# A change to a kernel

A Trainium2 kernel in raw Bass. Each change is traced through the code before it is run; then its result is given, and at the end why.

## The inputs

The reference program's inputs, by name, type and shape:

~~~text
x: float32 [8, 128, 512]
itok_B_0_7: int32 [8]
condB_scale: float32 [8]
itok_Bx4096x4096_0_255: int32 [8, 512, 512]
condB_wscale: float32 [8]
itok_Bx4096_0_255: int32 [8, 512]
condB_bscale: float32 [8]
_lenS: int32 [8]
L0_cond_W: float32 [512, 512]
L0_cond_Wr: float32 [8, 512]
L0_cond_A: float32 [8, 16, 512]
L0_cond_B: float32 [8, 512, 16]
L1_cond_weight: float32 [512, 512]
L1_cond_bias: float32 [512]
~~~

## The kernel

This version passes the check below. Lines that stand in the diff are not repeated here, as marked.

~~~python
import concourse.bass as bass
from concourse import mybir
from contextlib import ExitStack
P = 128
BATCH = 8
SEQ = 128
D = 512
E = 8
R = 16
NW = 8
TOP_K = 2
LANG_BIAS = 5.0
SCALING = 2.0
KC = D // P
TOK = BATCH * SEQ
HALVES = 2
TH = TOK // HALVES
TILES = TOK // P
# ... lines 19 to 30 stand in the diff
    ACT = mybir.ActivationFunctionType
    AX = mybir.AxisListType
    ctx = ExitStack()
    with ctx:
        def sb(name, shape, dt=fp32):
            return ctx.enter_context(nc.sbuf_tensor(name, shape, dt))
        def sem(name):
            return ctx.enter_context(nc.semaphore(name))
        res = sb("res", [P, HALVES, KC, TH])
        act_hi = sb("act_hi", [P, 3, KC, TH], f32r)
        act_lo = sb("act_lo", [P, 3, KC, TH], f32r)
        Y_SLOT = [2, 0]
        w0 = sb("w0", [P, KC, D])
# ... lines 44 to 66 stand in the diff
        shift = sb("shift", [P, 1])
        bprod = sb("bprod", [P, KC, NW])
        bsum = sb("bsum", [P, KC])
# ... lines 70 to 75 stand in the diff
        gap = sb("gap", [P, TILES])
        eg = sb("eg", [P, TILES])
        den = sb("den", [P, TILES])
        rden = sb("rden", [P, TILES])
        wts = sb("wts", [P, TILES, TOP_K])
# ... lines 81 to 113 stand in the diff
        gap_s = sem("gap_s")
# ... lines 115 to 150 stand in the diff
            sp.wait_ge(out_stored, 16 * HALVES * KC)
        @block.gpsimd
        def _(pool):
            nc.gpsimd.memset(ident[:, :], 0.0).then_inc(ident0, 1)
            nc.gpsimd.iota(lane[:, :, :], pattern=[[0, TOP_K], [1, E]], base=0, channel_multiplier=0,
                           allow_small_or_imprecise_dtypes=True).then_inc(lane_s, 1)
# ... lines 157 to 167 stand in the diff
                nc.gpsimd.tensor_tensor(act_lo[:, Y_SLOT[h], m, :], res[:, h, m, :],
                                        act_hi[:, Y_SLOT[h], m, :].bitcast(fp32),
# ... lines 170 to 199 stand in the diff
            def split_y(n):
# ... lines 201 to 230 stand in the diff
            def link(ins):
# ... lines 232 to 290 stand in the diff
                                        ALU.subtract).then_inc(hgT_lo_s, 1)
            def add_residual(n):
                h, m = n // KC, n % KC
# ... lines 294 to 335 stand in the diff
                nc.vector.scalar_tensor_tensor(res[:, h, o, :], bank[L1_BANK[h][o]][:, :], b1[:, o:o + 1],
                                               res[:, h, o, :], ALU.add, ALU.add).then_inc(out_s, 1)
        @block.tensor
        def _(pe):
            def mm3(dst, w_hi, w_lo, a_hi, a_lo, first, last):
                nc.tensor.matmul(dst, w_hi, a_hi, start=first, stop=False)
                nc.tensor.matmul(dst, w_hi, a_lo, start=False, stop=False)
                return nc.tensor.matmul(dst, w_lo, a_hi, start=False, stop=last)
            def l0_step(h, m, k):
                mm3(bank[L0_BANK[h][m]][:, :], w0_hi[:, k, m * P:(m + 1) * P], w0_lo[:, k, m * P:(m + 1) * P],
                    act_hi[:, h, k, :], act_lo[:, h, k, :], k == 0, False)
# ... lines 347 to 424 stand in the diff
    import concourse.bacc as bacc
    from concourse import mybir as mb
# ... lines 427 to 432 stand in the diff
    arrays = {
        "x_t": x.reshape(HALVES, TH, KC, P).transpose(3, 0, 2, 1),
# ... lines 435 to 446 stand in the diff
    for name in arrays:
        arrays[name] = np.ascontiguousarray(arrays[name])
        a = arrays[name]
        args.append(nc.dram_tensor(name, a.shape, mb.dt.from_np(a.dtype), kind="ExternalInput").ap())
    out = nc.dram_tensor("out_t", (P, HALVES, KC, TH), mb.dt.float32, kind="ExternalOutput").ap()
    cond_resid_kernel(nc, *args, out)
    r = run_bass_kernel_spmd(nc, [arrays], core_ids=[0])
    out_t = r.results[0]["out_t"]
    return out_t.transpose(1, 3, 2, 0).reshape(BATCH, SEQ, D)
~~~

## The check

Each version is built for the chip and then run in the instruction-level simulator with its race detector on. The run must end, and the outputs must be finite and agree with the reference within bounds. A version can fail by a data race, a semaphore race, a deadlock, NaN or inf, wrong values, a read of memory that it has not written, or a refusal by the build. The simulator fills memory that was never written with NaN and refuses most reads of bytes that still belong to an earlier tile.

## Change 1, to the kernel above

~~~diff
--- before.py
+++ after.py
@@ -19,12 +19,17 @@
 TPH = TILES // HALVES
 ER = E * R
 AG = ER + E
-PAIRS = TILES // 2
-WQ_SLOTS = 3
+PAIRS = KC // 2
+PD = 2 * D
+QUADS = NW // 2
+WQ_PIECES = PAIRS * QUADS
+WQ_SLOTS = 6
 H_BANKS = 3
-def cond_resid_kernel(nc, x_t, w0_t, ag_t, b_er, w1_t, wq_t, bias_t, bq_t, floats, ints, out_t):
+WARM = 9
+def cond_resid_kernel(nc, x_t, w0_t, ag_t, b_er, w1_t, wq_t, small_f, small_i, out_t):
     fp32 = mybir.dt.float32
     f32r = mybir.dt.float32r
+    bf16 = mybir.dt.bfloat16
     i32 = mybir.dt.int32
     u32 = mybir.dt.uint32
     ALU = mybir.AluOpType
@@ -44,23 +49,26 @@
         w0_hi = sb("w0_hi", [P, KC, D], f32r)
         w0_lo = sb("w0_lo", [P, KC, D], f32r)
         ag = sb("ag", [P, KC, AG])
-        ag_hi = sb("ag_hi", [P, KC, AG], f32r)
-        ag_lo = sb("ag_lo", [P, KC, AG], f32r)
+        ag_hl = sb("ag_hl", [P, KC, 2, AG], f32r)
         be = sb("be", [P, D])
         be_hi = sb("be_hi", [P, D], f32r)
         be_lo = sb("be_lo", [P, D], f32r)
-        w1 = sb("w1", [P, KC, D])
-        w1_hi = sb("w1_hi", [P, KC, D], f32r)
-        w1_lo = sb("w1_lo", [P, KC, D], f32r)
-        wq = sb("wq", [P, WQ_SLOTS, NW, D], i32)
-        hx = sb("hx", [P, TILES, AG])
+        w1 = sb("w1", [P, PAIRS, PD])
+        w1_hi = sb("w1_hi", [P, PAIRS, PD], f32r)
+        w1_lo = sb("w1_lo", [P, PAIRS, PD], f32r)
+        wq = sb("wq", [P, WQ_SLOTS, 2, PD], i32)
+        wqf = wq[:, :, :, :].bitcast(fp32)
+        hx = sb("hx", [P, TILES, 2, AG])
         hg = sb("hg", [P, TILES, ER])
         hgT_hi = sb("hgT_hi", [P, HALVES, TH], f32r)
         hgT_lo = sb("hgT_lo", [P, HALVES, TH], f32r)
-        fl = sb("fl", [P, 3, NW])
-        it = sb("it", [P, 2, NW], i32)
-        bias_o = sb("bias_o", [P, KC])
-        bq = sb("bq", [P, KC, NW], i32)
+        sf = sb("sf", [P, 3 * NW + KC])
+        scale, wscale, bscale = (sf[:, i * NW:(i + 1) * NW] for i in range(3))
+        bias_o = sf[:, 3 * NW:3 * NW + KC]
+        si = sb("si", [P, 2 * NW + KC * NW], i32)
+        expert = si[:, 0:NW]
+        length = si[:, NW:2 * NW]
+        bq = si[:, 2 * NW:2 * NW + KC * NW].rearrange("p (k i) -> p k i", k=KC)
         wcoef = sb("wcoef", [P, NW])
         bcoef = sb("bcoef", [P, NW])
         slen = sb("slen", [P, NW])
@@ -70,6 +78,7 @@
         b1 = sb("b1", [P, KC])
         lane = sb("lane", [P, TOP_K, E])
         lbias = sb("lbias", [P, TILES, E])
+        lg0 = sb("lg0", [P, TILES, E])
         lg = sb("lg", [P, TILES, E])
         top = sb("top", [P, TILES, 8])
         topi = sb("topi", [P, TILES, 8], u32)
@@ -81,33 +90,36 @@
         hot = sb("hot", [P, TILES, TOP_K, E])
         gates = sb("gates", [P, TILES, E])
         ident = sb("ident", [P, P])
+        zeros = sb("zeros", [P, TH], bf16)
+        tab = sb("tab", [P, 1])
         bank = [ctx.enter_context(nc.psum_tensor(f"bank{i}", [P, TH], fp32)) for i in range(8)]
-        L0_BANK = [[0, 1, 2, 3], [5, 6, 0, 1]]
-        H_BANK = [4 + p % H_BANKS for p in range(PAIRS)]
+        L0_BANK = [[0, 1, 2, 3], [6, 4, 5, 0]]
+        H_BANK = [4 + n % H_BANKS for n in range(TILES)]
         T_BANK = 7
-        L1_BANK = [[2, 3, 4, 7], [5, 6, 0, 1]]
+        L1_BANK = [[1, 2, 3, 7], [6, 4, 5, 0]]
         x_in = [[sem(f"x_in{h}{k}") for k in range(KC)] for h in range(HALVES)]
         w0_in = [sem(f"w0_in{k}") for k in range(KC)]
         ag_in = sem("ag_in")
         be_in = sem("be_in")
-        w1_in = sem("w1_in")
-        wq_in = [[sem(f"wq_in{k}{j}") for j in range(2)] for k in range(KC)]
-        fl_in = sem("fl_in")
-        it_in = sem("it_in")
-        bias_in = sem("bias_in")
-        bq_in = sem("bq_in")
+        w1_in = [sem(f"w1_in{q}") for q in range(PAIRS)]
+        wq_in = [sem(f"wq_in{j}") for j in range(WQ_PIECES)]
+        sf_in = sem("sf_in")
+        si_in = sem("si_in")
         out_stored = sem("out_stored")
         x_hi = sem("x_hi")
-        w0_hi_s = sem("w0_hi_s")
         ag_hi_s = sem("ag_hi_s")
         be_hi_s = sem("be_hi_s")
         w1_shifted = sem("w1_shifted")
         w1_hi_s = sem("w1_hi_s")
         hx_out = sem("hx_out")
+        wq_scaled = sem("wq_scaled")
         eg_s = sem("eg_s")
         hgT_hi_s = sem("hgT_hi_s")
         y_hi = sem("y_hi")
+        zeros_s = sem("zeros_s")
+        w0_hi_s = sem("w0_hi_s")
         w0_lo_s = sem("w0_lo_s")
+        x1_lo = sem("x1_lo")
         ag_lo_s = sem("ag_lo_s")
         be_lo_s = sem("be_lo_s")
         shift_s = sem("shift_s")
@@ -115,36 +127,51 @@
         hg_s = sem("hg_s")
         hgT_lo_s = sem("hgT_lo_s")
         y_s = sem("y_s")
-        dw_s = sem("dw_s")
+        dw_i = sem("dw_i")
         w1_lo_s = sem("w1_lo_s")
         out_s = sem("out_s")
         dve_step = sem("dve_step")
-        x_lo = sem("x_lo")
+        x0_lo = sem("x0_lo")
         y_lo = sem("y_lo")
         lane_s = sem("lane_s")
         ident0 = sem("ident0")
         ident_s = sem("ident_s")
-        pair_mm = sem("pair_mm")
+        hsum_s = sem("hsum_s")
+        pool_sum = sem("pool_sum")
+        tile_mm = sem("tile_mm")
         l0_mm = sem("l0_mm")
         hgT_mm = sem("hgT_mm")
         l1_mm = sem("l1_mm")
+        POOL_DELTAS = [2, 3, 4, 5]
+        def delta(q, i):
+            return (q * QUADS + i // 2) % WQ_SLOTS, i % 2
+        ADDS = [2, 5, 5, 4] + [5 + 2 * (j + 1) for j in range(QUADS)]
+        DW_DONE = [5, 5 + NW]
         block = ctx.enter_context(nc.Block())
         @block.sync
         def _(sp):
+            def load_wq(j):
+                if j >= WQ_SLOTS:
+                    sp.wait_ge(dw_i, ADDS[j - WQ_SLOTS])
+                q, d = j // QUADS, 2 * (j % QUADS)
+                sp.dma_start(wq[:, j % WQ_SLOTS, :, :], wq_t[:, q, d:d + 2, :]).then_inc(wq_in[j], 16)
             for k in range(KC):
                 sp.dma_start(res[:, 0, k, :], x_t[:, 0, k, :]).then_inc(x_in[0][k], 16)
                 sp.dma_start(w0[:, k, :], w0_t[:, k, :]).then_inc(w0_in[k], 16)
             sp.dma_start(ag[:, :, :], ag_t).then_inc(ag_in, 16)
+            sp.dma_start(sf[:, :], small_f).then_inc(sf_in, 16)
+            sp.dma_start(si[:, :], small_i).then_inc(si_in, 16)
+            sp.dma_start(w1[:, 0, :], w1_t[:, 0, :]).then_inc(w1_in[0], 16)
+            load_wq(0)
             for k in range(KC):
                 sp.dma_start(res[:, 1, k, :], x_t[:, 1, k, :]).then_inc(x_in[1][k], 16)
+            load_wq(1)
             sp.dma_start(be[:, :], b_er).then_inc(be_in, 16)
-            sp.dma_start(w1[:, :, :], w1_t).then_inc(w1_in, 16)
-            for k in range(KC):
-                if k >= WQ_SLOTS:
-                    sp.wait_ge(dw_s, k - WQ_SLOTS + 1)
-                for j in range(2):
-                    sp.dma_start(wq[:, k % WQ_SLOTS, 4 * j:4 * j + 4, :],
-                                 wq_t[:, k, 4 * j:4 * j + 4, :]).then_inc(wq_in[k][j], 16)
+            load_wq(2)
+            load_wq(3)
+            sp.dma_start(w1[:, 1, :], w1_t[:, 1, :]).then_inc(w1_in[1], 16)
+            for j in range(QUADS, WQ_PIECES):
+                load_wq(j)
             for n in range(HALVES * KC):
                 sp.wait_ge(out_s, n + 1)
                 sp.dma_start(out_t[:, n // KC, n % KC, :], res[:, n // KC, n % KC, :]).then_inc(out_stored, 16)
@@ -157,11 +184,28 @@
             pool.wait_ge(ident0, 1)
             nc.gpsimd.affine_select(out=ident[:, :], in_=ident[:, :], compare_op=ALU.not_equal, fill=1.0,
                                     base=0, pattern=[[-1, P]], channel_multiplier=1).then_inc(ident_s, 1)
-            for n in range(HALVES * KC):
-                h, k = n // KC, n % KC
-                pool.wait_ge(x_hi, n + 1)
-                nc.gpsimd.tensor_tensor(act_lo[:, h, k, :], res[:, h, k, :], act_hi[:, h, k, :].bitcast(fp32),
-                                        ALU.subtract).then_inc(x_lo, 1)
+            for k in range(KC):
+                pool.wait_ge(x_hi, k + 1)
+                nc.gpsimd.tensor_tensor(act_lo[:, 0, k, :], res[:, 0, k, :], act_hi[:, 0, k, :].bitcast(fp32),
+                                        ALU.subtract).then_inc(x0_lo, 1)
+            def sum_halves(h):
+                ts = slice(h * TPH, (h + 1) * TPH)
+                pool.wait_ge(hx_out, TPH * (h + 1))
+                nc.gpsimd.tensor_tensor(hg[:, ts, :], hx[:, ts, 0, 0:ER], hx[:, ts, 1, 0:ER],
+                                        ALU.add).then_inc(hsum_s, 1)
+            def sum_deltas(n):
+                i0, i1 = POOL_DELTAS[0], POOL_DELTAS[n + 1]
+                (s0, d0), (s1, d1) = delta(0, i0), delta(0, i1)
+                pool.wait_ge(wq_scaled, n + 2)
+                if n:
+                    pool.wait_ge(pool_sum, n)
+                nc.gpsimd.tensor_tensor(wqf[:, s0, d0, :], wqf[:, s0, d0, :], wqf[:, s1, d1, :],
+                                        ALU.add).then_inc(pool_sum, 1)
+            sum_halves(0)
+            sum_deltas(0)
+            sum_halves(1)
+            sum_deltas(1)
+            sum_deltas(2)
             for n in range(HALVES * KC):
                 h, m = n // KC, n % KC
                 pool.wait_ge(y_hi, n + 1)
@@ -170,30 +214,25 @@
                                         ALU.subtract).then_inc(y_lo, 1)
         @block.scalar
         def _(act):
-            act.dma_start(fl[:, :, :], floats.partition_broadcast(P)).then_inc(fl_in, 16)
-            act.dma_start(it[:, :, :], ints.partition_broadcast(P)).then_inc(it_in, 16)
-            act.dma_start(bias_o[:, :], bias_t).then_inc(bias_in, 16)
-            act.dma_start(bq[:, :, :], bq_t).then_inc(bq_in, 16)
-            for k in range(KC):
-                act.wait_ge(x_in[0][k], 16)
-                nc.scalar.copy(act_hi[:, 0, k, :], res[:, 0, k, :]).then_inc(x_hi, 1)
-                act.wait_ge(w0_in[k], 16)
-                nc.scalar.copy(w0_hi[:, k, :], w0[:, k, :]).then_inc(w0_hi_s, 1)
-            act.wait_ge(ag_in, 16)
-            nc.scalar.copy(ag_hi[:, :, :], ag[:, :, :]).then_inc(ag_hi_s, 1)
-            for k in range(KC):
-                act.wait_ge(x_in[1][k], 16)
-                nc.scalar.copy(act_hi[:, 1, k, :], res[:, 1, k, :]).then_inc(x_hi, 1)
-            act.wait_ge(be_in, 16)
-            nc.scalar.copy(be_hi[:, :], be[:, :]).then_inc(be_hi_s, 1)
-            def evacuate_pair(p):
-                act.wait_ge(pair_mm, p + 1)
-                nc.scalar.copy(hx[:, 2 * p:2 * p + 2, :],
-                               bank[H_BANK[p]][:, 0:2 * AG].rearrange("p (t c) -> p t c", t=2)).then_inc(hx_out, 1)
-            def exp_gap(h):
-                act.wait_ge(gap_s, h + 1)
-                nc.scalar.activation(eg[:, h * TPH:(h + 1) * TPH], gap[:, h * TPH:(h + 1) * TPH],
-                                     ACT.Exp).then_inc(eg_s, 1)
+            act.wait_ge(zeros_s, 1)
+            nc.scalar.activation(tab[:, :], zeros[:, 0:1], ACT.Exp)
+            def split_x(h, k):
+                act.wait_ge(x_in[h][k], 16)
+                nc.scalar.copy(act_hi[:, h, k, :], res[:, h, k, :]).then_inc(x_hi, 1)
+            def evacuate(n):
+                act.wait_ge(tile_mm, n + 1)
+                nc.scalar.copy(hx[:, n, :, :],
+                               bank[H_BANK[n]][:, 0:2 * AG].rearrange("p (t c) -> p t c", t=2)).then_inc(hx_out, 1)
+            def shift_w1(q):
+                act.wait_ge(w1_in[q], 16)
+                act.wait_ge(shift_s, 1)
+                nc.scalar.activation(w1[:, q, :], w1[:, q, :], ACT.Identity,
+                                     bias=shift[:, 0:1]).then_inc(w1_shifted, 1)
+            def scale_delta(i):
+                s, d = delta(0, i)
+                act.wait_ge(wq_in[i // 2], 16)
+                nc.scalar.activation(wqf[:, s, d, :], wq[:, s, d, :], ACT.Copy,
+                                     scale=wcoef[:, i:i + 1]).then_inc(wq_scaled, 1)
             def split_hgT(h):
                 act.wait_ge(hgT_mm, h + 1)
                 nc.scalar.copy(hgT_hi[:, h, :], bank[T_BANK][:, :]).then_inc(hgT_hi_s, 1)
@@ -201,30 +240,39 @@
                 h, m = n // KC, n % KC
                 act.wait_ge(y_s, n + 1)
                 nc.scalar.copy(act_hi[:, Y_SLOT[h], m, :], res[:, h, m, :]).then_inc(y_hi, 1)
-            def split_w1(k):
-                act.wait_ge(dw_s, k + 1)
-                nc.scalar.copy(w1_hi[:, k, :], w1[:, k, :]).then_inc(w1_hi_s, 1)
-            evacuate_pair(0)
-            evacuate_pair(1)
-            act.wait_ge(w1_in, 16)
-            act.wait_ge(shift_s, 1)
-            nc.scalar.activation(w1[:, :, :], w1[:, :, :], ACT.Identity, bias=shift[:, 0:1]).then_inc(w1_shifted, 1)
-            evacuate_pair(2)
-            exp_gap(0)
-            evacuate_pair(3)
-            exp_gap(1)
+            def split_w1(q):
+                act.wait_ge(dw_i, DW_DONE[q])
+                nc.scalar.copy(w1_hi[:, q, :], w1[:, q, :]).then_inc(w1_hi_s, 1)
+            for k in range(KC):
+                split_x(0, k)
+            act.wait_ge(ag_in, 16)
+            nc.scalar.copy(ag_hl[:, :, 0, :], ag[:, :, :]).then_inc(ag_hi_s, 1)
+            shift_w1(0)
+            for k in range(KC):
+                split_x(1, k)
+            for n in range(TPH):
+                evacuate(n)
+            scale_delta(2)
+            evacuate(4)
+            scale_delta(3)
+            evacuate(5)
+            act.wait_ge(be_in, 16)
+            nc.scalar.copy(be_hi[:, :], be[:, :]).then_inc(be_hi_s, 1)
+            evacuate(6)
+            scale_delta(4)
+            evacuate(7)
+            act.wait_ge(gap_s, 1)
+            nc.scalar.activation(eg[:, :], gap[:, :], ACT.Exp).then_inc(eg_s, 1)
+            scale_delta(5)
             split_hgT(0)
-            for n in range(KC):
+            shift_w1(1)
+            split_hgT(1)
+            split_y(0)
+            split_y(1)
+            split_w1(0)
+            for n in range(2, 2 * KC):
                 split_y(n)
-            split_hgT(1)
-            split_w1(0)
-            split_y(4)
-            split_y(5)
             split_w1(1)
-            split_y(6)
-            split_y(7)
-            split_w1(2)
-            split_w1(3)
         @block.vector
         def _(dve):
             steps = [0]
@@ -232,59 +280,79 @@
                 steps[0] += 1
                 ins.then_inc(dve_step, 1)
                 dve.wait_ge(dve_step, steps[0])
-            for k in range(KC):
+            nc.vector.memset(zeros[:, :], 0.0).then_inc(zeros_s, 1)
+            for k in range(KC):
+                dve.wait_ge(w0_in[k], 16)
+                nc.vector.tensor_copy(w0_hi[:, k, :], w0[:, k, :]).then_inc(w0_hi_s, 1)
                 dve.wait_ge(w0_hi_s, k + 1)
                 nc.vector.tensor_tensor(w0_lo[:, k, :], w0[:, k, :], w0_hi[:, k, :].bitcast(fp32),
                                         ALU.subtract).then_inc(w0_lo_s, 1)
+            dve.wait_ge(sf_in, 16)
+            dve.wait_ge(si_in, 16)
+            nc.vector.tensor_tensor(wcoef[:, :], scale, wscale, ALU.mult)
+            nc.vector.tensor_tensor(bcoef[:, :], scale, bscale, ALU.mult)
+            link(nc.vector.tensor_tensor(slen[:, :], scale, length, ALU.mult))
+            link(nc.vector.reduce_sum(shift[:, 0:1], slen[:, :], axis=AX.X))
+            nc.vector.tensor_scalar(b1[:, :], bias_o, shift[:, 0:1], None, ALU.add).then_inc(shift_s, 1)
             dve.wait_ge(ag_hi_s, 1)
-            nc.vector.tensor_tensor(ag_lo[:, :, :], ag[:, :, :], ag_hi[:, :, :].bitcast(fp32),
+            nc.vector.tensor_tensor(ag_hl[:, :, 1, :], ag[:, :, :], ag_hl[:, :, 0, :].bitcast(fp32),
                                     ALU.subtract).then_inc(ag_lo_s, 1)
-            dve.wait_ge(fl_in, 16)
-            dve.wait_ge(it_in, 16)
-            nc.vector.tensor_tensor(wcoef[:, :], fl[:, 0, :], fl[:, 1, :], ALU.mult)
-            nc.vector.tensor_tensor(bcoef[:, :], fl[:, 0, :], fl[:, 2, :], ALU.mult)
-            link(nc.vector.tensor_tensor(slen[:, :], fl[:, 0, :], it[:, 1, :], ALU.mult))
-            link(nc.vector.reduce_sum(shift[:, 0:1], slen[:, :], axis=AX.X))
-            dve.wait_ge(bq_in, 16)
-            dve.wait_ge(bias_in, 16)
-            nc.vector.tensor_scalar(b1[:, :], bias_o[:, :], shift[:, 0:1], None, ALU.add).then_inc(shift_s, 1)
-            link(nc.vector.tensor_tensor(bprod[:, :, :], bq[:, :, :],
+            link(nc.vector.tensor_tensor(bprod[:, :, :], bq,
                                          bcoef[:, :].unsqueeze(1).to_broadcast([P, KC, NW]), ALU.mult))
             link(nc.vector.reduce_sum(bsum[:, :], bprod[:, :, :], axis=AX.X))
             link(nc.vector.tensor_tensor(b1[:, :], b1[:, :], bsum[:, :], ALU.add))
             dve.wait_ge(lane_s, 1)
             link(nc.vector.tensor_tensor(lbias[:, :, :], lane[:, 0, :].unsqueeze(1).to_broadcast([P, TILES, E]),
-                                         it[:, 0, :].unsqueeze(2).to_broadcast([P, TILES, E]), ALU.is_equal))
+                                         expert.unsqueeze(2).to_broadcast([P, TILES, E]), ALU.is_equal))
             link(nc.vector.tensor_scalar(lbias[:, :, :], lbias[:, :, :], LANG_BIAS, None, ALU.mult))
-            dve.wait_ge(be_hi_s, 1)
-            nc.vector.tensor_tensor(be_lo[:, :], be[:, :], be_hi[:, :].bitcast(fp32), ALU.subtract).then_inc(be_lo_s, 1)
-            def route(h):
-                ts = slice(h * TPH, (h + 1) * TPH)
-                dve.wait_ge(hx_out, 2 * (h + 1))
-                link(nc.vector.tensor_tensor(lg[:, ts, :], hx[:, ts, ER:AG], lbias[:, ts, :], ALU.add))
-                for n in range(h * TPH, (h + 1) * TPH):
+            adds = [0]
+            def added(ins):
+                adds[0] += 1
+                ins.then_inc(dw_i, 1)
+            def add_delta(q, i):
+                s, d = delta(q, i)
+                if i % 2 == 0:
+                    dve.wait_ge(wq_in[q * QUADS + i // 2], 16)
+                if i == 0:
+                    dve.wait_ge(w1_shifted, q + 1)
+                elif adds[0]:
+                    dve.wait_ge(dw_i, adds[0])
+                added(nc.vector.scalar_tensor_tensor(w1[:, q, :], wq[:, s, d, :], wcoef[:, i:i + 1],
+                                                     w1[:, q, :], ALU.mult, ALU.add))
+            def add_pool_sum():
+                s, d = delta(0, POOL_DELTAS[0])
+                dve.wait_ge(pool_sum, len(POOL_DELTAS) - 1)
+                dve.wait_ge(dw_i, adds[0])
+                added(nc.vector.tensor_tensor(w1[:, 0, :], w1[:, 0, :], wqf[:, s, d, :], ALU.add))
+            def route():
+                dve.wait_ge(hx_out, TILES)
+                link(nc.vector.tensor_tensor(lg0[:, :, :], hx[:, :, 0, ER:AG], hx[:, :, 1, ER:AG], ALU.add))
+                link(nc.vector.tensor_tensor(lg[:, :, :], lg0[:, :, :], lbias[:, :, :], ALU.add))
+                for n in range(TILES):
                     last = nc.vector.max(top[:, n, :], lg[:, n, :])
                 link(last)
-                nc.vector.tensor_tensor(gap[:, ts], top[:, ts, 1], top[:, ts, 0], ALU.subtract).then_inc(gap_s, 1)
-                for n in range(h * TPH, (h + 1) * TPH):
+                nc.vector.tensor_tensor(gap[:, :], top[:, :, 1], top[:, :, 0], ALU.subtract).then_inc(gap_s, 1)
+                for n in range(TILES):
                     last = nc.vector.max_index(topi[:, n, :], top[:, n, :], lg[:, n, :])
                 link(last)
                 nc.vector.tensor_tensor(
-                    hot[:, ts, :, :], lane[:, :, :].unsqueeze(1).to_broadcast([P, TPH, TOP_K, E]),
-                    topi[:, ts, 0:TOP_K].unsqueeze(3).to_broadcast([P, TPH, TOP_K, E]), ALU.is_equal)
-                dve.wait_ge(eg_s, h + 1)
-                link(nc.vector.tensor_scalar(den[:, ts], eg[:, ts], 1.0, None, ALU.add))
-                link(nc.vector.reciprocal(rden[:, ts], den[:, ts]))
-                nc.vector.tensor_scalar(wts[:, ts, 0], rden[:, ts], SCALING, None, ALU.mult)
-                link(nc.vector.scalar_tensor_tensor(wts[:, ts, 1], eg[:, ts], SCALING, rden[:, ts],
+                    hot[:, :, :, :], lane[:, :, :].unsqueeze(1).to_broadcast([P, TILES, TOP_K, E]),
+                    topi[:, :, 0:TOP_K].unsqueeze(3).to_broadcast([P, TILES, TOP_K, E]), ALU.is_equal)
+                dve.wait_ge(eg_s, 1)
+                link(nc.vector.tensor_scalar(den[:, :], eg[:, :], 1.0, None, ALU.add))
+                link(nc.vector.reciprocal(rden[:, :], den[:, :]))
+                nc.vector.tensor_scalar(wts[:, :, 0], rden[:, :], SCALING, None, ALU.mult)
+                link(nc.vector.scalar_tensor_tensor(wts[:, :, 1], eg[:, :], SCALING, rden[:, :],
                                                     ALU.mult, ALU.mult))
-                link(nc.vector.tensor_tensor(hot[:, ts, :, :], hot[:, ts, :, :],
-                                             wts[:, ts, :].unsqueeze(3).to_broadcast([P, TPH, TOP_K, E]), ALU.mult))
-                link(nc.vector.tensor_tensor(gates[:, ts, :], hot[:, ts, 0, :], hot[:, ts, 1, :], ALU.add))
-                nc.vector.tensor_tensor(
-                    hg[:, ts, :].rearrange("p t (e r) -> p t e r", e=E),
-                    hx[:, ts, 0:ER].rearrange("p t (e r) -> p t e r", e=E),
-                    gates[:, ts, :].unsqueeze(3).to_broadcast([P, TPH, E, R]), ALU.mult).then_inc(hg_s, 1)
+                link(nc.vector.tensor_tensor(hot[:, :, :, :], hot[:, :, :, :],
+                                             wts[:, :, :].unsqueeze(3).to_broadcast([P, TILES, TOP_K, E]), ALU.mult))
+                link(nc.vector.tensor_tensor(gates[:, :, :], hot[:, :, 0, :], hot[:, :, 1, :], ALU.add))
+            def gate_h(h):
+                ts = slice(h * TPH, (h + 1) * TPH)
+                dve.wait_ge(hsum_s, h + 1)
+                h4 = hg[:, ts, :].rearrange("p t (e r) -> p t e r", e=E)
+                nc.vector.tensor_tensor(h4, h4, gates[:, ts, :].unsqueeze(3).to_broadcast([P, TPH, E, R]),
+                                        ALU.mult).then_inc(hg_s, 1)
             def hgT_low(h):
                 dve.wait_ge(hgT_hi_s, h + 1)
                 nc.vector.tensor_tensor(hgT_lo[:, h, :], bank[T_BANK][:, :], hgT_hi[:, h, :].bitcast(fp32),
@@ -294,42 +362,42 @@
                 dve.wait_ge(l0_mm, n + 1)
                 nc.vector.tensor_tensor(res[:, h, m, :], bank[L0_BANK[h][m]][:, :], res[:, h, m, :],
                                         ALU.add).then_inc(y_s, 1)
-            def add_deltas(k, i0, i1):
-                for i in range(i0, i1):
-                    if i % 4 == 0:
-                        dve.wait_ge(wq_in[k][i // 4], 16)
-                    ins = nc.vector.scalar_tensor_tensor(w1[:, k, :], wq[:, k % WQ_SLOTS, i, :], wcoef[:, i:i + 1],
-                                                         w1[:, k, :], ALU.mult, ALU.add)
-                    if i < NW - 1:
-                        link(ins)
-                    else:
-                        ins.then_inc(dw_s, 1)
-            def w1_low(k):
-                dve.wait_ge(w1_hi_s, k + 1)
-                nc.vector.tensor_tensor(w1_lo[:, k, :], w1[:, k, :], w1_hi[:, k, :].bitcast(fp32),
+            def w1_low(q):
+                dve.wait_ge(w1_hi_s, q + 1)
+                nc.vector.tensor_tensor(w1_lo[:, q, :], w1[:, q, :], w1_hi[:, q, :].bitcast(fp32),
                                         ALU.subtract).then_inc(w1_lo_s, 1)
-            route(0)
-            route(1)
-            dve.wait_ge(w1_shifted, 1)
+            add_delta(0, 0)
+            add_delta(0, 1)
+            for k in range(KC):
+                dve.wait_ge(x_hi, KC + k + 1)
+                nc.vector.tensor_tensor(act_lo[:, 1, k, :], res[:, 1, k, :], act_hi[:, 1, k, :].bitcast(fp32),
+                                        ALU.subtract).then_inc(x1_lo, 1)
+            dve.wait_ge(be_hi_s, 1)
+            nc.vector.tensor_tensor(be_lo[:, :], be[:, :], be_hi[:, :].bitcast(fp32), ALU.subtract).then_inc(be_lo_s, 1)
+            route()
+            gate_h(0)
+            gate_h(1)
+            add_delta(0, 6)
             hgT_low(0)
-            add_deltas(0, 0, 4)
-            for n in range(KC):
-                add_residual(n)
+            add_delta(0, 7)
+            add_pool_sum()
             hgT_low(1)
-            add_deltas(0, 4, 8)
+            add_residual(0)
+            add_residual(1)
+            add_delta(1, 0)
+            add_residual(2)
+            w1_low(0)
+            add_residual(3)
+            add_delta(1, 1)
             add_residual(4)
-            w1_low(0)
-            add_deltas(1, 0, 4)
+            add_delta(1, 2)
             add_residual(5)
-            add_deltas(1, 4, 8)
             add_residual(6)
+            add_delta(1, 3)
+            add_residual(7)
+            for i in range(4, NW):
+                add_delta(1, i)
             w1_low(1)
-            add_deltas(2, 0, 4)
-            add_residual(7)
-            add_deltas(2, 4, 8)
-            w1_low(2)
-            add_deltas(3, 0, 8)
-            w1_low(3)
             for n in range(HALVES * KC):
                 h, o = n // KC, n % KC
                 dve.wait_ge(l1_mm, n + 1)
@@ -347,78 +415,86 @@
             def lora_step(h, m):
                 mm3(bank[L0_BANK[h][m]][:, :], be_hi[:, m * P:(m + 1) * P], be_lo[:, m * P:(m + 1) * P],
                     hgT_hi[:, h, :], hgT_lo[:, h, :], False, True).then_inc(l0_mm, 1)
-            def experts(p):
-                if p >= H_BANKS:
-                    pe.wait_ge(hx_out, p - H_BANKS + 1)
-                for j in range(2):
-                    n = 2 * p + j
-                    h, c = n // TPH, (n % TPH) * P
-                    dst = bank[H_BANK[p]][:, j * AG:(j + 1) * AG]
-                    for k in range(KC):
-                        last = mm3(dst, act_hi[:, h, k, c:c + P], act_lo[:, h, k, c:c + P],
-                                   ag_hi[:, k, :], ag_lo[:, k, :], k == 0, k == KC - 1)
-                last.then_inc(pair_mm, 1)
+            def experts(n):
+                if n >= H_BANKS:
+                    pe.wait_ge(hx_out, n - H_BANKS + 1)
+                h, c = n // TPH, (n % TPH) * P
+                for k in range(KC):
+                    nc.tensor.matmul(bank[H_BANK[n]][:, 0:2 * AG], act_hi[:, h, k, c:c + P],
+                                     ag_hl[:, k, :, :].rearrange("p t c -> p (t c)"), start=k == 0, stop=False)
+                    last = nc.tensor.matmul(bank[H_BANK[n]][:, 0:AG], act_lo[:, h, k, c:c + P],
+                                            ag_hl[:, k, 0, :], start=False, stop=k == KC - 1)
+                last.then_inc(tile_mm, 1)
             def transpose_hg(h):
                 pe.wait_ge(hg_s, h + 1)
                 for j in range(TPH):
                     last = nc.tensor.transpose(bank[T_BANK][:, j * P:(j + 1) * P], hg[:, h * TPH + j, :], ident[:, :])
                 last.then_inc(hgT_mm, 1)
             def l1_step(h, o, k):
-                s = Y_SLOT[h]
-                return mm3(bank[L1_BANK[h][o]][:, :], w1_hi[:, k, o * P:(o + 1) * P], w1_lo[:, k, o * P:(o + 1) * P],
+                s, c = Y_SLOT[h], (k % 2) * D + o * P
+                return mm3(bank[L1_BANK[h][o]][:, :], w1_hi[:, k // 2, c:c + P], w1_lo[:, k // 2, c:c + P],
                            act_hi[:, s, k, :], act_lo[:, s, k, :], k == 0, k == KC - 1)
-            for k in range(KC):
-                pe.wait_ge(w0_hi_s, k + 1)
-                pe.wait_ge(x_hi, k + 1)
+            pe.wait_ge(zeros_s, 1)
+            for _ in range(WARM):
+                nc.tensor.matmul(bank[T_BANK][:, :], zeros[:, 0:P], zeros[:, :], start=True, stop=True)
+            pe.wait_ge(w0_hi_s, 1)
+            pe.wait_ge(x_hi, 1)
+            for m in range(KC):
+                nc.tensor.matmul(bank[L0_BANK[0][m]][:, :], w0_hi[:, 0, m * P:(m + 1) * P], act_hi[:, 0, 0, :],
+                                 start=True, stop=False)
+            pe.wait_ge(w0_lo_s, 1)
+            for m in range(KC):
+                nc.tensor.matmul(bank[L0_BANK[0][m]][:, :], w0_lo[:, 0, m * P:(m + 1) * P], act_hi[:, 0, 0, :],
+                                 start=False, stop=False)
+            pe.wait_ge(x0_lo, 1)
+            for m in range(KC):
+                nc.tensor.matmul(bank[L0_BANK[0][m]][:, :], w0_hi[:, 0, m * P:(m + 1) * P], act_lo[:, 0, 0, :],
+                                 start=False, stop=False)
+            for k in range(1, KC):
                 pe.wait_ge(w0_lo_s, k + 1)
-                pe.wait_ge(x_lo, k + 1)
+                pe.wait_ge(x0_lo, k + 1)
                 for m in range(KC):
                     l0_step(0, m, k)
-            pe.wait_ge(ag_hi_s, 1)
             pe.wait_ge(ag_lo_s, 1)
-            experts(0)
-            experts(1)
-            pe.wait_ge(x_hi, 2 * KC)
-            pe.wait_ge(x_lo, 2 * KC)
-            experts(2)
-            experts(3)
-            pe.wait_ge(hx_out, 2)
+            for n in range(TPH):
+                experts(n)
+            pe.wait_ge(x1_lo, KC)
+            for n in range(TPH, TILES):
+                experts(n)
+            pe.wait_ge(hx_out, TILES - 2)
             for k in range(KC):
                 l0_step(1, 0, k)
+            pe.wait_ge(hx_out, TILES - 1)
+            for k in range(KC):
+                l0_step(1, 1, k)
             pe.wait_ge(ident_s, 1)
             transpose_hg(0)
-            pe.wait_ge(be_hi_s, 1)
+            pe.wait_ge(hx_out, TILES)
+            for k in range(KC):
+                l0_step(1, 2, k)
+            pe.wait_ge(hgT_lo_s, 1)
+            transpose_hg(1)
             pe.wait_ge(be_lo_s, 1)
-            pe.wait_ge(hgT_lo_s, 1)
             for m in range(KC):
                 lora_step(0, m)
-            transpose_hg(1)
-            pe.wait_ge(hx_out, 3)
-            for k in range(KC):
-                l0_step(1, 1, k)
             pe.wait_ge(hgT_lo_s, 2)
-            lora_step(1, 0)
-            lora_step(1, 1)
-            for m in range(2, KC):
-                pe.wait_ge(y_s, m - 1)
-                for k in range(KC):
-                    l0_step(1, m, k)
+            for m in range(KC - 1):
                 lora_step(1, m)
-            pe.wait_ge(y_s, KC)
-            pe.wait_ge(hx_out, PAIRS)
-            pe.wait_ge(y_lo, KC)
-            for k in range(KC):
-                pe.wait_ge(w1_hi_s, k + 1)
-                pe.wait_ge(w1_lo_s, k + 1)
+            pe.wait_ge(y_s, 1)
+            for k in range(KC):
+                l0_step(1, KC - 1, k)
+            lora_step(1, KC - 1)
+            pe.wait_ge(w1_lo_s, 1)
+            for h in range(HALVES):
+                pe.wait_ge(y_lo, (h + 1) * KC)
                 for o in range(KC):
-                    last = l1_step(0, o, k)
-                    if k == KC - 1:
-                        last.then_inc(l1_mm, 1)
-            pe.wait_ge(y_lo, 2 * KC)
-            for o in range(KC):
-                for k in range(KC):
-                    last = l1_step(1, o, k)
-                last.then_inc(l1_mm, 1)
+                    for k in range(2):
+                        l1_step(h, o, k)
+            pe.wait_ge(w1_lo_s, 2)
+            for h in range(HALVES):
+                for o in range(KC):
+                    l1_step(h, o, 2)
+                    l1_step(h, o, 3).then_inc(l1_mm, 1)
 def kernel(x, itok_B_0_7, condB_scale, itok_Bx4096x4096_0_255, condB_wscale, itok_Bx4096_0_255, condB_bscale,
            _lenS, L0_cond_W, L0_cond_Wr, L0_cond_A, L0_cond_B, L1_cond_weight, L1_cond_bias):
     import numpy as np
@@ -427,6 +503,8 @@
     from concourse.bass_utils import run_bass_kernel_spmd
     def rows_on_partitions(m):
         return np.asarray(m).reshape(KC, P, -1).transpose(1, 0, 2)
+    def every_partition(v):
+        return np.broadcast_to(np.asarray(v), (P, NW))
     x = np.asarray(x)
     ag = np.concatenate([np.asarray(L0_cond_A).reshape(ER, D), np.asarray(L0_cond_Wr)], axis=0)
     wq = np.asarray(itok_Bx4096x4096_0_255)
@@ -435,12 +513,13 @@
         "w0_t": rows_on_partitions(np.asarray(L0_cond_W).T),
         "ag_t": rows_on_partitions(ag.T),
         "b_er": np.asarray(L0_cond_B).transpose(0, 2, 1).reshape(ER, D),
-        "w1_t": rows_on_partitions(np.asarray(L1_cond_weight).T),
-        "wq_t": wq.transpose(2, 0, 1).reshape(KC, P, NW, D).transpose(1, 0, 2, 3),
-        "bias_t": np.asarray(L1_cond_bias).reshape(KC, P).T,
-        "bq_t": np.asarray(itok_Bx4096_0_255).reshape(NW, KC, P).transpose(2, 1, 0),
-        "floats": np.stack([np.asarray(condB_scale), np.asarray(condB_wscale), np.asarray(condB_bscale)]),
-        "ints": np.stack([np.asarray(itok_B_0_7), np.asarray(_lenS)]),
+        "w1_t": rows_on_partitions(np.asarray(L1_cond_weight).T).reshape(P, PAIRS, PD),
+        "wq_t": wq.transpose(2, 0, 1).reshape(PAIRS, 2, P, NW, D).transpose(2, 0, 3, 1, 4).reshape(P, PAIRS, NW, PD),
+        "small_f": np.concatenate([every_partition(condB_scale), every_partition(condB_wscale),
+                                   every_partition(condB_bscale), np.asarray(L1_cond_bias).reshape(KC, P).T], axis=1),
+        "small_i": np.concatenate([every_partition(itok_B_0_7), every_partition(_lenS),
+                                   np.asarray(itok_Bx4096_0_255).reshape(NW, KC, P).transpose(2, 1, 0).reshape(P, -1)],
+                                  axis=1),
     }
     nc = bacc.Bacc("TRN2", target_bir_lowering=False, num_devices=1)
     args = []
~~~

### Trace

1. Hunks in order.
 - Constants: `PAIRS` is 2, `PD` 1024, `QUADS` 4, `WQ_PIECES` 8, `WQ_SLOTS` 6; two packed inputs replace six.
 - Buffers: `ag_hl` joins hi and lo, `w1*` become [P,2,1024], `wq` becomes [P,6,2,1024] with an fp32 view `wqf`, and `hx` doubles. `sf`, `si`, `lg0`, `zeros` and `tab` are new.
 - Banks: `L0_BANK`, `H_BANK` and `L1_BANK` are remapped; semaphores are renamed.
 - Sync: `load_wq` streams pieces against `dw_i`.
 - Pool: x half 0, `sum_halves`, `sum_deltas`, then `act_lo` of y.
 - Scalar: warm Exp, splits, evacuations, `scale_delta`.
 - Vector: w0 splits, new delta order, x half 1, one `route`, `gate_h`.
 - Tensor: warm matmuls, reordered L0, one `experts` per tile, L1 in two passes.
 - Host: packed layouts.

2. Space. `wq` is 6·2·1024·4 = 49152 bytes, as 3·8·512·4 was. The large buffers (`res` 16384, `act_*` 49152, `w0*` 24576, `ag*` 6528, `be*` 6144, `w1*` 24576, `wq` 49152, `hx` 8704, `hg` and `hgT` 12288) sum to 197504 bytes; the small ones add about 4 KiB. That is some 11 KiB below 208 KiB. An `experts` output has 2·136 = 272 columns, within a bank's 512.

3. Host layout. `wq.transpose(2,0,1)` is (in, NW, out); the reshape and transpose give (P, pair, i, k within pair, out). `l1_step` reads `w1_hi[:, k // 2, c:c + P]` with c = (k%2)·512 + o·128, the same order. `small_f` has 24+4 columns, `small_i` 16+32, matching the slices of `sf` and `si`.

4. Start-up. Does anything read `zeros` early? Scalar and tensor both do `wait_ge(zeros_s, 1)`. Warm matmuls fill bank 7 and nothing reads that result; `transpose_hg` rewrites it from the same queue. `w0_hi` now comes from vector `tensor_copy`, followed by `wait_ge(w0_hi_s, k + 1)` before its read.

5. L0 half 0. For k=0, hi·hi starts each of banks 0–3 after `w0_hi_s` 1 and `x_hi` 1; lo·hi waits `w0_lo_s` 1; hi·lo waits `x0_lo` 1. For k=1..3 the lo semaphores reach k+1, and each lo producer waited for its hi. Each product appears once.

6. Experts. For k=0 the 272-column matmul has start true, and `act_lo`·hi adds to columns 0:136. Does the missing stop on columns 136:272 matter? The Trainium skill's PSUM page says that on hardware the last flag has no observable effect and a synchronised read of a partial sum is allowed; here the tile's last matmul, into columns 0:136 of the same bank, has stop true, and `evacuate` waits `tile_mm`. Banks are 4,5,6,4,5,6,4,5. Tile 3 waits `hx_out` 1, tile 7 waits 5 (tile 4, bank 5). Half 1 waits `x1_lo` 4, which follows `x_hi` 8.

7. L0 half 1 banks. m=0 uses bank 6, last held by tile 5: `hx_out` 6. m=1 uses bank 4, tile 6: 7. m=2 uses bank 5, tile 7: 8. m=3 uses bank 0, read by `add_residual(0)`: `y_s` 1. All four thresholds fit.

8. Transposes. `hg` is written by Pool (`hsum_s`), gated in place by vector after `wait_ge(hsum_s, h + 1)`, then `hg_s`. `transpose_hg(1)` waits `hgT_lo_s` 1; that subtraction itself waited `hgT_hi_s` 1, so both readers of bank 7 are done.

9. Delta slots. Question: can a DMA overwrite a slot in use? Only j=6 and 7 wait. j=6 goes to slot 0 (deltas 0,1) at `dw_i` 2; j=7 goes to slot 1 at `dw_i` 5. Counting vector adds for pair 0: delta 0 →1, 1 →2, 6 →3, 7 →4, `add_pool_sum` →5. The fifth reads slot 1 after `pool_sum` 3, which covers Pool's reads and the scalar writes before them. Pair 1 uses slots 4,5,0,1, with `wq_in[4..7]` awaited on even i. No overlap remains.

10. Pool sums. Scalar scales deltas 2,3,4,5 in that order. `sum_deltas(0)` waits `wq_scaled` 2, (1) waits 3, (2) waits 4; n=1 and n=2 also wait `pool_sum` n, closing the read after write across Pool instructions. `scale_delta` reads `wcoef`; does scalar wait for it? `shift_w1(0)` earlier on the same queue waited `shift_s`, raised after the linked `slen` that follows `wcoef` on vector. Copy with a pointer scale is legal by the Trainium skill's ScalarE page, which gives every ACTIVATE a per-partition scale. In place i32 to fp32 keeps four bytes per element.

11. w1 chain. `add_delta(0,0)` waits `w1_shifted` 1; later adds wait `dw_i` at `adds[0]`. `add_delta(1,0)` skips that wait but touches pair 1, guarded by `w1_shifted` 2. `split_w1` waits 5 and 13; 13 is 5+8. One engine increments `dw_i`, so no other increment can fill a wait.

12. Deadlock walk. Scalar stops at `gap_s`; vector reaches it after `be_hi_s` (raised after `evacuate(5)`) and `hx_out` 8 (raised before the stop). Vector's `eg_s` wait is met next. `gate_h(1)` needs Pool's `sum_halves(1)`, behind `sum_deltas(0)`, whose scale 3 precedes `evacuate(5)`. `hgT_low(0)` needs transpose 0; PE has by then only `hx_out` waits. `add_pool_sum` needs `scale_delta(5)`, issued before `split_hgT(0)`. `w1_low(0)` needs `split_w1(0)`: `y_s` 2 and `dw_i` 5, both earlier on vector. Of SP's loads, `dw_i` 2 and 5 need only ones already issued, pieces 0–3 among them. No cycle.

13. L1. Half 0 uses banks 1,2,3,7 after `y_lo` 4, which implies `y_s` 4 and so residuals 1–3 read, with `hgT_low(1)` earlier. Half 1 uses 6,4,5,0 after `y_lo` 8. k=0,1 run first, k=2,3 add with start false, and no other start touches those banks. `act_hi` slot 0 is rewritten by `split_y(4)` after `l0_mm` 5, past all its half-0 reads. Output writes to `res` follow `l1_mm`, after both `y_lo` waits.

14. Routing. `lg0` adds the two `hx` halves under a link, then `lbias`; every eight-tile operand is written before use, and `gates` is linked before `gate_h`.

15. Weighing. No fault followed from any step. The riskiest access is the reload of `wq` slot 1 while Pool sums live there, closed by `ADDS` entry 5 counting `add_pool_sum`. What stays open is a builder rule on the new operand forms. The forecast is a pass.

Verdict before the run: it passes the check (chance of passing: 83 in 100).

### Result

The version passed the check.

## Why change 1 passed

A near version failed with a data race:

~~~text
PsumBankConflict: PSUM bank conflict (core 0): Activation READ(bank5) and the earlier PE WRITE(bank5) both use PSUM bank 5, partitions 0-31, and nothing orders them: the earlier instruction is PE instruction #128 and engine Activation is only synchronized with PE instructions through #121.
Prior Instruction I-534 :  PE Matmult out=[dt.float32@bank5_set:[[512, 128], [1, 512]]] in=[dt.float32r@act_hi_set+3072:[[6144, 128], [1, 512]], dt.float32r@w0_hi_set+1024:[[2048, 128], [1, 128]]] start_tensor_calc=False stop_tensor_calc=False tile_size=(128, 128) tile_position=(0, 0) 
[cut]
~~~

From that version to this one:

~~~diff
--- before.py
+++ after.py
@@ -94,8 +94,8 @@
         tab = sb("tab", [P, 1])
         bank = [ctx.enter_context(nc.psum_tensor(f"bank{i}", [P, TH], fp32)) for i in range(8)]
-        L0_BANK = [[0, 1, 2, 3], [5, 6, 4, 0]]
+        L0_BANK = [[0, 1, 2, 3], [6, 4, 5, 0]]
         H_BANK = [4 + n % H_BANKS for n in range(TILES)]
         T_BANK = 7
-        L1_BANK = [[1, 2, 3, 7], [5, 6, 4, 0]]
+        L1_BANK = [[1, 2, 3, 7], [6, 4, 5, 0]]
         x_in = [[sem(f"x_in{h}{k}") for k in range(KC)] for h in range(HALVES)]
         w0_in = [sem(f"w0_in{k}") for k in range(KC)]
@@ -146,5 +146,6 @@
         def delta(q, i):
             return (q * QUADS + i // 2) % WQ_SLOTS, i % 2
-        ADDS = [2, 3, 3, 5] + [5 + 2 * (j + 1) for j in range(QUADS)]
+        ADDS = [2, 5, 5, 4] + [5 + 2 * (j + 1) for j in range(QUADS)]
+        DW_DONE = [5, 5 + NW]
         block = ctx.enter_context(nc.Block())
         @block.sync
@@ -241,5 +242,5 @@
                 nc.scalar.copy(act_hi[:, Y_SLOT[h], m, :], res[:, h, m, :]).then_inc(y_hi, 1)
             def split_w1(q):
-                act.wait_ge(dw_i, ADDS[QUADS * (q + 1) - 1])
+                act.wait_ge(dw_i, DW_DONE[q])
                 nc.scalar.copy(w1_hi[:, q, :], w1[:, q, :]).then_inc(w1_hi_s, 1)
             for k in range(KC):
@@ -267,8 +268,8 @@
             shift_w1(1)
             split_hgT(1)
-            for n in range(KC):
-                split_y(n)
+            split_y(0)
+            split_y(1)
             split_w1(0)
-            for n in range(KC, 2 * KC):
+            for n in range(2, 2 * KC):
                 split_y(n)
             split_w1(1)
@@ -464,4 +465,5 @@
             for k in range(KC):
                 l0_step(1, 0, k)
+            pe.wait_ge(hx_out, TILES - 1)
             for k in range(KC):
                 l0_step(1, 1, k)
~~~

The place most easily broken is the start of the half-1 L0 groups, where PE reuses banks that scalar `evacuate` may still be reading.

`H_BANK` gives tile 5 bank 6, tile 6 bank 4 and tile 7 bank 5. `L0_BANK[1] = [6, 4, 5, 0]` follows that order of evacuation. `pe.wait_ge(hx_out, TILES - 2)` is 6 and frees bank 6, `TILES - 1` is 7 and frees bank 4, `TILES` is 8 and frees bank 5. Bank 0 waits for `y_s` 1.

The near version had `[5, 6, 4, 0]`, so `l0_step(1, 0, k)` wrote bank 5 after `hx_out` 6, although tile 7 was still there. The offsets act_hi_set+3072 and w0_hi_set+1024 are h=1, k=2, m=0, with start false. PE #128 is the seventh instruction after #121, as hi·hi of k=2 would be if #121 ends tile 7. The Activation READ is likely `evacuate(7)`; its line is cut.

The rule comes from the message and the Trainium skill's PSUM page: two engines may not touch one bank and quadrant at once, and a semaphore must order them. Here the `hx_out` count does so.

The trace in hindsight. The forecast was right. Step 7 decided it: it paired each half-1 bank with the tile that last held it, and the thresholds 6, 7, 8 and `y_s` 1 recount correctly. Step 12 is false where it says "PE has by then only hx_out waits": before `transpose_hg(0)` finishes, PE also passes `ident_s` 1 and `hg_s` 1. Both are raised without needing `hgT_low(0)`, so no cycle appears. Step 1 is false where it says "two packed inputs replace six": `small_f` and `small_i` replace four, `bias_t`, `bq_t`, `floats` and `ints`; nothing later rests on that count. Step 15 chose `wq` slot 1 as the riskiest access, while the near run failed at bank 5. The pass settles the open doubt about builder rules on the new operand forms. It settles nothing about the chip, which was not run.

To carry over. When a PSUM bank list is permuted against a partial evacuation count, compute which tile last held each reused bank and check that the count awaited before its first new write covers that tile.
